# A change to a kernel

A Trainium2 kernel in Tile. Each change is traced through the code before it is run; then its result is given, and at the end why.

## The inputs

The reference program's inputs, by name, type and shape:

~~~text
L0_attn_x: float32 [8, 512, 256]
L0_attn_conv_w: float32 [256, 1, 3]
L0_attn_maa_x: float32 [256]
L0_attn_maa_w: float32 [256]
L0_attn_maa_k: float32 [256]
L0_attn_maa_v: float32 [256]
L0_attn_maa_r: float32 [256]
L0_attn_maa_g: float32 [256]
L0_attn_maa_w1: float32 [256, 160]
L0_attn_maa_w2: float32 [5, 32, 256]
L0_attn_time_decay: float32 [256]
L0_attn_decay_w1: float32 [256, 64]
L0_attn_decay_w2: float32 [64, 256]
L0_attn_Wr: float32 [256, 256]
L0_attn_Wk: float32 [256, 256]
L0_attn_Wv: float32 [256, 256]
L0_attn_Wg: float32 [256, 256]
L0_attn_Wo: float32 [256, 256]
L0_attn_ln_w: float32 [256]
L0_attn_ln_b: float32 [256]
L0_attn_gate_w: float32 [256, 256]
L0_attn_gate_b: float32 [256]
L0_ffn_Wg: float32 [8, 256]
L0_ffn_W1: float32 [8, 704, 256]
L0_ffn_W2: float32 [8, 704, 256]
L0_ffn_W3: float32 [8, 256, 704]
L1_attn_norm1_w: float32 [256]
L1_attn_norm2_w: float32 [256]
L1_attn_g_wq: float32 [256, 256]
L1_attn_g_kv_down: float32 [256, 64]
L1_attn_g_k_up: float32 [64, 64]
L1_attn_g_v_up: float32 [64, 64]
L1_attn_g_wo: float32 [256, 256]
L1_attn_l_wq: float32 [256, 256]
L1_attn_l_wk: float32 [256, 64]
L1_attn_l_wv: float32 [256, 64]
L1_attn_l_wo: float32 [256, 256]
L1_ffn_router_w: float32 [16, 256]
L1_ffn_correction_bias: float32 [16]
L1_ffn_gate_w: float32 [16, 256, 64]
L1_ffn_up_w: float32 [16, 256, 64]
L1_ffn_down_w: float32 [16, 64, 256]
L1_ffn_shared_gate_w: float32 [512, 256]
L1_ffn_shared_up_w: float32 [512, 256]
L1_ffn_shared_down_w: float32 [256, 512]
~~~

## The kernel

This version passes the check below. Parts that the changes do not touch are left out, as marked.

~~~python
from contextlib import ExitStack
import numpy as np
import concourse.bass as bass
import concourse.tile as tile
from concourse import mybir
from concourse._compat import with_exitstack
F32 = mybir.dt.float32
I32 = mybir.dt.int32
AF = mybir.ActivationFunctionType
ALU = mybir.AluOpType
AX = mybir.AxisListType
PSUM = bass.MemoryType.PSUM
DRAM = bass.MemoryType.DRAM
ENG = mybir.EngineType
PINNED = {ENG.PE, ENG.DVE, ENG.Activation, ENG.SP}
P = 128
B, T, D = 8, 512, 256
NC = D // P
NT = T // P
H = 16
HD = 16
PAD = 2
E0, H0 = 8, 704
NJ0 = H0 // P
CH = 256
NS = CH // P
TOP0 = 2
NCH = B * T * TOP0 // CH + E0 - 1
NSLOT = NCH * CH
NTT = B * NT
# ... lines 31 to 38 left out
FMAX = float(np.finfo(np.float32).max)
VECS = (
    "conv0", "conv1", "conv2", "maa_x", "maa_w", "maa_k", "maa_v", "maa_r", "maa_g",
    "time_decay", "ln_w", "ln_b", "gate_b", "norm1_w", "norm2_w",
)
VEC = {n: i for i, n in enumerate(VECS)}
_C = {}
# ... lines 46 to 52 stand in the diff
    _C[_n] = (_at, _at + _w)
    _at += _w
NCONST = _at
FIRST_L1 = _C["tri16"][0]
def constants():
    f = np.float32
    p, q = np.arange(P)[:, None], np.arange(P)[None, :]
    out = np.zeros((P, NCONST), f)
    def put(name, a):
        lo, hi = _C[name]
        out[:, lo:hi] = np.broadcast_to(np.asarray(a, f).reshape(-1, hi - lo), (P, hi - lo))
    put("ident", p == q)
    put("take", np.arange(32 + 24)[None, :] == 24 + p // HD)
    block = (p % 8 == q % 8).astype(f) / HD
    put("mean", block)
    put("center", (p == q).astype(f) - block)
    for name, n in (("tri8", E0), ("tri16", E1), ("tri4", G1)):
        put(name, np.arange(n)[None, :] < np.arange(n)[:, None])
# ... lines 71 to 77 stand in the diff
    put("band", (gap >= 0) & (gap < WIN))
    for s, base in (("g", 1000000.0), ("l", 10000.0)):
        inv = f(1.0) / f(base) ** (np.arange(0, HD, 2, dtype=f) / f(HD))
        ang = np.arange(T, dtype=f)[:, None] * inv[None, :]
        cos = np.repeat(np.cos(ang), 2, axis=1)
        sin = np.stack([-np.sin(ang), np.sin(ang)], axis=-1).reshape(T, HD)
        for name, a in ((f"cos_{s}", cos), (f"sin_{s}", sin)):
            put(name, a.reshape(NT, P, HD).transpose(1, 0, 2).reshape(P, NT * HD))
    return out
def by_value():
    row = np.arange(D)
    c, g, s, hh = row // P, row % P // 32, row % 32 // 8, row % 8
    return c * P + hh * HD + 4 * s + g
def bc(ap, axis, n):
    shape = list(ap.shape)
    shape.insert(axis, n)
    return ap.unsqueeze(axis).to_broadcast(shape)
def tokens(x):
    return x.rearrange("(n p) d -> p n d", p=P)
def then(*gens):
    for gen in gens:
        yield from gen
class Turns:
    def __init__(self):
        self.running = []
    def add(self, *gens):
        self.running += gens
    def turn(self):
        for gen in list(self.running):
            if next(gen, self) is self:
                self.running.remove(gen)
    def finish(self):
        while self.running:
            self.turn()
@with_exitstack
def two_layers(ctx: ExitStack, tc: tile.TileContext, a: dict, out: bass.AP):
    nc = tc.nc
    vec_e, act_e, pool_e, pe = nc.vector, nc.scalar, nc.gpsimd, nc.tensor
    const = ctx.enter_context(tc.tile_pool(name="const", bufs=1))
    stream = ctx.enter_context(tc.tile_pool(name="stream", bufs=1, space=DRAM))
    small = ctx.enter_context(tc.tile_pool(name="small", bufs=2))
    hold = ctx.enter_context(tc.tile_pool(name="hold", bufs=1))
    shares_at = ctx.enter_context(tc.tile_pool(name="shares", bufs=3, space=DRAM))
    def held(i, shape, name):
        return hold.tile(shape, F32, tag=f"held{i}", name=name)
    cst = const.tile([P, FIRST_L1], F32, name="cst")
    act_e.dma_start(cst, a["cst"][:, :FIRST_L1])
    C = {n: cst[:, lo:hi] for n, (lo, hi) in _C.items() if hi <= FIRST_L1}
# ... lines 126 to 135 left out
        C[n] = cstr[:, _C[n][0] - first1 : _C[n][1] - first1]
    def V(name, c):
        return vecs[:, VEC[name], c : c + 1]
    vec_e.tensor_scalar(
        vecs[:, VEC["conv1"], :], vecs[:, VEC["conv1"], :], 1.0, None, ALU.subtract
    )
    after = [stream.tile([T, D], F32, name=f"after{b}", tag=f"after{b}") for b in range(B)]
    outs = stream.tile([NSLOT, D], F32, name="outs")
    slot = [const.tile([P, NTT], I32, name=f"slot{i}", tag=f"slot{i}") for i in range(2)]
    wslot = [const.tile([P, NTT], F32, name=f"wslot{i}", tag=f"wslot{i}") for i in range(2)]
    mhalf = const.tile([P, NT * (H + KVH)], F32, name="mhalf")
    pool_e.memset(mhalf, -0.5)
    geps = const.tile([P, 1], F32, name="geps")
    vec_e.memset(geps, 1e-05 * 8.0**2)
    def rsqrt(o, x, n):
        pool_e.tensor_tensor(o, x, mhalf[:, :n], ALU.pow)
    def layer_norm(dst, src, tag):
        st = small.tile([P, NT, 6], F32, tag="bnst", name=f"bnst_{tag}")
        mv = small.tile([P, NT, 2], F32, tag="bnmv", name=f"bnmv_{tag}")
        for t in range(NT):
            vec_e.bn_stats(st[:, t, :], src[:, t, :])
            vec_e.bn_aggr(mv[:, t, :], st[:, t, :])
# ... lines 158 to 163 stand in the diff
            )
    def chosen(dst, s, n, k, tri, temp, tag):
        rows = s.shape[1]
        gt = temp([P, rows, n, n], f"gt{n}", f"gt{n}_{tag}")
        eq = temp([P, rows, n, n], f"eq{n}", f"eq{n}_{tag}")
        other, own = bc(s, 2, n), bc(s, 3, n)
        vec_e.tensor_tensor(gt, other, own, ALU.is_gt)
        vec_e.tensor_tensor(eq, other, own, ALU.is_equal)
        vec_e.tensor_tensor(
            eq.rearrange("p r i j -> p r (i j)"), eq.rearrange("p r i j -> p r (i j)"),
            bc(tri, 1, rows), ALU.mult,
# ... lines 175 to 177 left out
        vec_e.tensor_scalar(dst, dst, float(k), None, ALU.is_lt)
    def transposed(bank, src, name):
        out = []
        for c in range(NC):
            ps = bank(f"{name}{c}")
# ... lines 183 to 188 left out
    done = set()
    def until(*what):
        while what not in done:
            yield
    own = {}
    place_of = {}
    def entry(b):
        if b >= 3:
            yield from until("out", b - 3)
        bank, temp = place_of["bank"], place_of["temp"]
        acc = held(b % 3, [P, NT, D], f"acc{b}")
        nc.sync.dma_start(acc, tokens(after[b]))
        for half in range(2):
            ys = []
            for t in range(2 * half, 2 * half + 2):
                n = b * NT + t
                for i in range(2):
                    y = temp([P, D], "y0", f"y0_{n}_{i}", 4)
                    pool_e.indirect_dma_start(
                        out=y, out_offset=None, in_=outs,
                        in_offset=bass.IndirectOffsetOnAxis(ap=slot[i][:, n : n + 1], axis=0),
                    )
                    ys.append((t, n, i, y))
            yield
            yield
            for t, n, i, y in ys:
                vec_e.scalar_tensor_tensor(
                    acc[:, t, :], y, wslot[i][:, n : n + 1], acc[:, t, :], ALU.mult, ALU.add
# ... lines 217 to 236 stand in the diff
        pss = transposed(bank, x, f"x_{b}")
        yield
        xT = held(6 + b % 2, [P, NC, T], f"xT_{b}")
        for c in range(NC):
            act_e.copy(xT[:, c, :], pss[c])
        own[b] = acc, x, xT
        done.add(("x", b))
        yield
        ps = bank(f"lg_{b}")
        for t in range(NT):
            for c in range(NC):
                pe.matmul(
                    ps[:, t * E1 : (t + 1) * E1], xT[:, c, t * P : (t + 1) * P], rtw[:, c, :],
# ... lines 250 to 252 left out
        def rt(n, tag):
            return small.tile([P, NT, n], F32, tag=tag, name=f"{tag}_{b}", bufs=1)
        s, sb, sel = rt(E1, "rs"), rt(E1, "rsb"), rt(E1, "rsel")
# ... lines 256 to 282 left out
        ps = bank(f"cT_{b}")
# ... lines 284 to 292 left out
    with ExitStack() as l0:
        l0.enter_context(tc.manual_schedule(engines=PINNED))
        keep = l0.enter_context(tc.tile_pool(name="keep0", bufs=1))
        rw = l0.enter_context(tc.tile_pool(name="rw", bufs=1))
        side = ExitStack()
        ew = side.enter_context(tc.tile_pool(name="ew", bufs=2, side="right"))
        hpool = side.enter_context(tc.tile_pool(name="h0", bufs=4, side="right"))
        ex = side.enter_context(tc.tile_pool(name="ex", bufs=2, side="right"))
        dram = l0.enter_context(tc.tile_pool(name="dram", bufs=2, space=DRAM))
        ps_gu = l0.enter_context(tc.tile_pool(name="ps_gu", bufs=4, space=PSUM))
        ps_rw = l0.enter_context(tc.tile_pool(name="ps_rw", bufs=2, space=PSUM))
        ps_e = l0.enter_context(tc.tile_pool(name="ps_e", bufs=1, space=PSUM))
        ps_s = l0.enter_context(tc.tile_pool(name="ps_s", bufs=1, space=PSUM))
        wmix = keep.tile([P, 6, NC, D], F32, name="wmix")
        act_e.dma_start(wmix, a["wmix"])
        m1w = keep.tile([P, NC, 160], F32, name="m1w")
        act_e.dma_start(m1w, a["maa_w1"])
        m2a = keep.tile([P, D], F32, name="m2a")
        act_e.dma_start(m2a, a["maa_w2"][0:P])
        m2b = keep.tile([96, D], F32, name="m2b")
        act_e.dma_start(m2b[64:, :], a["maa_w2"][P : P + 32])
        dw1 = keep.tile([P, NC, 64], F32, name="dw1")
        act_e.dma_start(dw1, a["decay_w1"])
        dw2 = keep.tile([64, D], F32, name="dw2")
# ... lines 317 to 335 stand in the diff
                ps = ps_gu.tile([P, T], F32, tag="gu", name=f"xt_{b}_{c}")
                for t in range(NT):
                    pe.transpose(
                        ps[:, t * P : (t + 1) * P], xn[:, t, c * P : (c + 1) * P], ident
                    )
                t = rw.tile([P, T], F32, tag="kv", name=f"xT_{b}_{c}", bufs=4)
                act_e.copy(t, ps)
# ... lines 343 to 349 stand in the diff
                        ps[:, t * E0 : (t + 1) * E0], xT[c][:, t * P : (t + 1) * P], wg0[:, c, :],
                        start=c == 0, stop=c == NC - 1,
                    )
            yield
# ... lines 354 to 362 stand in the diff
                return x.rearrange("p t e -> p (t e)")
            n = NTT * E0
            one = tmp([P, P], "one", "gn")
            vec_e.memset(one, 1.0)
# ... lines 367 to 372 stand in the diff
                out=flat(upto), data0=C["fresh"], data1=flat(cnt), initial=0.0,
                op0=ALU.mult, op1=ALU.add,
            )
            nf = T * B // CH
            over = tmp([P, E0, nf], "over", "gn")
            vec_e.tensor_tensor(over, bc(upto[:, :, NTT - 1], 2, nf), bc(C["full"], 1, E0), ALU.is_gt)
            ch, chto = tmp([P, E0], "ch"), tmp([P, E0], "chto")
            vec_e.tensor_reduce(ch, over, AX.X, ALU.add)
            vec_e.tensor_tensor_scan(
# ... lines 382 to 393 stand in the diff
            vec_e.tensor_tensor(upto, upto, bc(chto, 2, NTT), ALU.add)
            pos = tmp([P, NTT, E0], "pos", "gn")
            vec_e.tensor_tensor(
                pos, ps[:, 0, :].rearrange("p (t e) -> p t e", e=E0),
                upto.rearrange("p e t -> p t e"), ALU.add,
            )
            at, low, high = tmp([P, NTT, E0], "at", "gt8"), tmp([P, NTT], "low"), tmp([P, NTT], "high")
            vec_e.tensor_scalar(at, pos, -1.0, float(NSLOT), ALU.mult, ALU.add)
            vec_e.tensor_tensor(at, at, pick0, ALU.mult)
            vec_e.tensor_reduce(low, at, AX.X, ALU.max)
            vec_e.tensor_scalar(low, low, -1.0, float(NSLOT), ALU.mult, ALU.add)
            vec_e.tensor_copy(slot[0], low)
# ... lines 406 to 428 stand in the diff
                out=w, out_offset=None, in_=of,
                in_offset=bass.IndirectOffsetOnAxis(ap=wrow[:, i : i + 1], axis=0),
            )
# ... lines 432 to 440 stand in the diff
            for c in range(NC):
                for n in range(NS):
                    pe.transpose(
                        ps[:, c, n * P : (n + 1) * P], xs[:, n, c * P : (c + 1) * P], ident
                    )
# ... lines 446 to 452 stand in the diff
                wd = weights(i, "wdn", a["w0_dn"], DN0, 1)
                xT = ex.tile([P, NC, CH], F32, tag="xT", name=f"xsT_{i}", bufs=1)
                act_e.copy(xT, xps)
                if i + 1 < NCH:
                    nxt = weights(i + 1, "wgu", a["w0_gu"], GU0, 2)
                    xs = load_slots(i + 1)
                yield
                def hidden(o, at):
                    for c in range(NC):
                        pe.matmul(
                            o, w[:, at + c * P : at + (c + 1) * P], xT[:, c, :],
                            start=c == 0, stop=c == NC - 1,
                        )
                hs = [hpool.tile([P, 2, CH], F32, tag="h", name=f"h_{i}_{j}") for j in range(3)]
                def product(j, g, u):
                    n = 2 - j // 2
                    vec_e.tensor_tensor(hs[j][:, :n, :], hs[j][:, :n, :], u[:, :n, :], ALU.mult)
                    if n == 1:
                        o = hs[j][64:, 1, :]
                        vec_e.tensor_tensor(o, o, g[64:, 1, :], ALU.mult)
                last = None
                for j in range(3):
                    g = ps_gu.tile([P, 2, CH], F32, tag="gu", name=f"g_{i}_{j}")
# ... lines 476 to 480 left out
                    u = ps_gu.tile([P, 2, CH], F32, tag="gu", name=f"u_{i}_{j}")
# ... lines 482 to 487 left out
                    last = g, u
                    yield
                if i + 1 < NCH:
                    ps = turned(i + 1, xs)
                product(2, *last)
                yield
                y = ps_gu.tile([P, NS, D], F32, tag="gu", name=f"y_{i}")
                for n in range(NS):
                    for j in range(NJ0 + 1):
                        lo = 64 * (j == NJ0)
                        pe.matmul(
                            y[:, n, :], hs[j // 2][lo:, j % 2, n * P : (n + 1) * P],
                            wd[lo:, j * D : (j + 1) * D], start=j == 0, stop=j == NJ0,
                        )
                        if j % 3 == 2:
                            yield
                ys = ex.tile([P, NS, D], F32, tag="ys", name=f"ys_{i}", bufs=1)
                act_e.copy(ys, y)
                pool_e.dma_start(
                    outs[i * CH : (i + 1) * CH].rearrange("(n p) d -> p n d", p=P), ys
# ... lines 508 to 529 stand in the diff
                        ps, wmix[:, w, c, co * P : (co + 1) * P], xs[c],
# ... lines 531 to 580 stand in the diff
                            pe.matmul(ps, m2a[rows, cols], t5a[rows, :], start=True, stop=True)
                        else:
                            pe.matmul(ps, m2b[64:, cols], t5b, start=True, stop=True)
# ... lines 584 to 667 stand in the diff
            kv = rw.tile([P, NV, T], F32, tag="kv", name=f"kv{c}{vg}_{b}", bufs=4)
# ... lines 669 to 675 stand in the diff
            todo = [(b, c, vg) for b in range(B) for c in range(NC) for vg in range(STEPS)]
            kvs = {todo[0]: spread(*todo[0])}
            late = []
            for n, (b, c, vg) in enumerate(todo):
                if c == vg == 0:
# ... lines 681 to 688 stand in the diff
                if len(late) == 2:
                    for sums in late:
                        sums()
# ... lines 692 to 698 stand in the diff
                    vec_e.tensor_tensor_scan(
                        out=kv[:, i, :], data0=qc, data1=kv[:, i, :], initial=0.0,
                        op0=ALU.mult, op1=ALU.add,
                    )
                    vec_e.tensor_tensor_scan(
                        out=kv[:, i, ::-1], data0=dc[:, ::-1], data1=kv[:, i, ::-1],
# ... lines 705 to 707 left out
                vec_e.tensor_tensor(kv, kv, bc(rc, 1, NV), ALU.mult)
                def sums(b=b, c=c, vg=vg, kv=kv, y=y, z=z, x=x):
                    for i in range(NV):
                        r0, at = (vg * NV + i) % 4 * 32, (vg * NV + i) // 4
                        pe.matmul(
                            y[r0 : r0 + 32, :], C["take"][:, 24 - 8 * at : 56 - 8 * at],
                            kv[:, i, :], start=at == 0, stop=at == 3, skip_group_check=True,
                        )
                    if vg == STEPS - 1:
                        turns.add(ending(b, c, y, z, x))
                late.append(sums)
                yield
# ... lines 720 to 726 stand in the diff
            vec_e.tensor_tensor(yg, sig[:, c, :], y, ALU.mult)
            yield
            yc = ps_e.tile([P, T], F32, tag="e", name=f"yc{c}_{b}")
            pe.matmul(yc, C["center"], yg, start=True, stop=True)
            yield
            sq = rw.tile([P, T], F32, tag="gn", name=f"sq{c}_{b}", bufs=2)
            act_e.activation(sq, yc, AF.Square)
            zc = z[:, c, :]
            act_e.copy(zc, yc)
            yield
            var = ps_rw.tile([P, NT, 8], F32, tag="rw", name=f"var{c}_{b}")
            for t in range(NT):
                pe.matmul(
                    var[:, t, :], sq[:, t * P : (t + 1) * P], C["mean"][:, :8],
# ... lines 741 to 743 left out
            sd = rw.tile([P, NT, 8], F32, tag="sd", name=f"sd{c}_{b}")
            act_e.activation(sd, var, AF.Sqrt, bias=geps)
# ... lines 746 to 751 left out
            rs = ps_rw.tile([P, T], F32, tag="rw", name=f"rs{c}_{b}")
# ... lines 753 to 757 left out
            vec_e.tensor_scalar(zc, zc, V("ln_w", c), V("ln_b", c), ALU.mult, ALU.add)
            pool_e.tensor_tensor(zc, zc, g[:, c, :], ALU.mult)
# ... lines 760 to 762 left out
            made.pop(b)
            yield
            for t in range(0, NT, 2):
                ps = ps_e.tile([P, 2, D], F32, tag="e", name=f"o{t}_{b}")
# ... lines 767 to 771 left out
                        )
                yield
                vec_e.tensor_tensor(x[:, t : t + 2, :], x[:, t : t + 2, :], ps, ALU.add)
            yield
            yield
            nc.sync.dma_start(tokens(after[b]), x)
# ... lines 778 to 798 stand in the diff
            yield
            act_e.dma_start(cstr, a["cst"][:, first1:last1])
            act_e.dma_start(rtw, a["router_w"])
            act_e.dma_start(cbias, a["correction_bias"].to_broadcast([P, E1]))
            tag_of = {
                "y0": ("xf", 4), "gt4": ("t5a", 1), "eq4": ("th", 1), "gt16": ("dx", 1),
                "eq16": ("xnT", 1), "cT": ("xf", 4),
            }
            place_of["bank"] = lambda name: ps_gu.tile([P, T], F32, tag="gu", name=name)
            place_of["temp"] = lambda shape, tag, name, bufs=1: rw.tile(
                shape, F32, tag=tag_of[tag][0], name=name, bufs=tag_of[tag][1]
            )
            turns.add(entry(0))
            for _ in range(6):
                yield
            for name, of, shape in (
                ("gq", "g_wq", [P, NC, D]), ("go", "g_wo", [P, NC, D]),
                ("lqkv", "l_wqkv", [P, NC, D + P]),
            ):
                W[name] = pool.tile(shape, F32, name=name)
                act_e.dma_start(W[name], a[of])
                yield
            for j in range(NF1):
                w1.append(pool.tile([P, 3, D], F32, name=f"w1_{j}", tag=f"w1_{j}"))
                act_e.dma_start(w1[j], a["w1"][j])
                yield
        W, w1 = {}, []
# ... lines 826 to 832 stand in the diff
        turns.finish()
    with ExitStack() as l1:
        l1.enter_context(tc.manual_schedule(engines=PINNED))
        keep = l1.enter_context(tc.tile_pool(name="keep1", bufs=1))
        at = l1.enter_context(tc.tile_pool(name="at", bufs=1))
# ... lines 838 to 840 left out
        cst1 = keep.tile([P, NCONST - last1], F32, name="cst1")
        act_e.dma_start(cst1, a["cst"][:, last1:])
        for n, (lo, hi) in _C.items():
            if lo >= last1:
                C[n] = cst1[:, lo - last1 : hi - last1]
        gq, go, lqkv = W["gq"], W["go"], W["lqkv"]
        gdown = keep.tile([P, NC, 64], F32, name="gdown")
        act_e.dma_start(gdown, a["g_kv_down"])
        gup = keep.tile([64, P], F32, name="gup")
        act_e.dma_start(gup, a["g_up"])
        lo_w = keep.tile([P, NC, D], F32, name="lo_w")
# ... lines 852 to 854 left out
        def bank(name):
            return ps_w.tile([P, T], F32, tag="w", name=name)
        place_of["bank"] = bank
        place_of["temp"] = lambda shape, tag, name, bufs=1: at.tile(
            shape, F32, tag={"gt4": "gt16", "eq4": "eq16"}.get(tag, tag), name=name, bufs=bufs
        )
        def rms_scale(sq, name):
            rs = at.tile([P, NT], F32, tag=f"rms{name[0]}", name=f"rms_{name}", bufs=3)
# ... lines 863 to 879 left out
        def heads_of(n):
# ... lines 881 to 884 left out
            xg = at.tile([P, NC, T], F32, tag="xg", name=f"xg_{name}")
            if window:
# ... lines 887 to 890 left out
                pss = transposed(bank, x, f"xl_{b}")
# ... lines 892 to 894 left out
                rs = rms_scale(sq, name)
                yield
            else:
                yield from until("x", b)
                x, xT = own[b][1:3]
# ... lines 900 to 904 left out
                rs = rms_scale(sq, name)
# ... lines 906 to 920 left out
            last = []
            for t in range(NT + 2):
# ... lines 923 to 934 left out
                if t % 2 == 0 and t:
# ... lines 936 to 944 left out
                    last = last[2:]
# ... lines 946 to 986 left out
            pss = transposed(bank, qn, f"qT_{name}")
            yield
            out = []
            for i in range(3):
# ... lines 991 to 997 left out
                if i < 2:
                    pss = transposed(bank, kpad[:, :, i, :], f"kT{i}_{name}")
# ... lines 1000 to 1066 left out
        def divided(n, c, odd, att, o):
# ... lines 1068 to 1088 left out
            pss = transposed(bank, att, f"attT_{name}")
# ... lines 1090 to 1096 left out
            pss = []
# ... lines 1098 to 1113 left out
            acc = own[b][0]
# ... lines 1115 to 1176 left out
        turns = Turns()
# ... lines 1178 to 1181 left out
        for _ in attentions(turns):
# ... lines 1183 to 1191 left out
    def experts(gate, up, down):
        def cut(w, lo, hi):
            return w[:, lo:hi].reshape(E0, hi - lo, NC, P).transpose(0, 3, 2, 1)
        parts = []
        for j in range(NJ0):
            for w in (gate, up):
                parts.append(cut(w, j * P, (j + 1) * P).reshape(E0, P, D))
        half = [cut(w, NJ0 * P, H0) for w in (gate, up)]
        parts.append(np.concatenate(half, axis=3).reshape(E0, P, D))
        d = np.zeros((E0, NJ0 + 1, P, D), np.float32)
        dT = down.transpose(0, 2, 1)
        d[:, :NJ0] = dT[:, : NJ0 * P].reshape(E0, NJ0, P, D)
        d[:, NJ0, 64:] = dT[:, NJ0 * P :]
        dn = d.transpose(0, 2, 1, 3).reshape(E0 * P, DN0)
        return np.concatenate(parts, axis=2).reshape(E0 * P, GU0), dn
# ... lines 1207 to 1219 left out
    gu, dn = experts(f0["W1"], f0["W2"], f0["W3"])
# ... lines 1221 to 1268 left out
~~~

## The check

Each version is built for the chip and then run in the instruction-level simulator with its race detector on. The run must end, and the outputs must be finite and agree with the reference within bounds. A version can fail by a data race, a semaphore race, a deadlock, NaN or inf, wrong values, a read of memory that it has not written, or a refusal by the build. The simulator fills memory that was never written with NaN and refuses most reads of bytes that still belong to an earlier tile. Tile gives a tile its slot at its first write; tiles of one tag take their slots in the order in which the code first writes them, while other ready work may be reordered; a deadlock over slots is found when the kernel is built.

## Change 1, to the kernel above

~~~diff
--- before.py
+++ after.py
@@ -46,7 +46,7 @@
 _at = 0
 for _n, _w in (
     ("ident", P), ("take", 32 + 24), ("mean", P), ("center", P), ("tri8", E0 * E0),
-    ("before", P), ("fresh", E0 * NTT), ("full", T * B // CH), ("chunk", NCH), ("part", 1),
+    ("before", P), ("fresh", E0 * NTT), ("full", T * B // CH), ("count", P), ("part", 1),
     ("tri16", E1 * E1), ("tri4", G1 * G1), ("causal", P), ("band", P + WIN),
     ("cos_g", NT * HD), ("sin_g", NT * HD), ("cos_l", NT * HD), ("sin_l", NT * HD),
 ):
@@ -71,7 +71,7 @@
     put("before", p < q)
     put("fresh", np.arange(E0 * NTT)[None, :] % NTT != 0)
     put("full", np.arange(T * B // CH)[None, :] * CH)
-    put("chunk", np.arange(NCH)[None, :])
+    put("count", np.arange(P)[None, :])
     put("part", p)
     put("causal", p <= q)
     gap = np.arange(P + WIN)[None, :] - p
@@ -158,6 +158,7 @@
         rs = small.tile([P, NT], F32, tag="bnrs", name=f"bnrs_{tag}")
         vec_e.tensor_scalar(rs, mv[:, :, 1], 1e-05, None, ALU.add)
         rsqrt(rs, rs, NT)
+        yield
         for t in range(NT):
             vec_e.tensor_scalar(
                 dst[:, t, :], src[:, t, :], mv[:, t, 0:1], rs[:, t : t + 1], ALU.subtract, ALU.mult
@@ -217,20 +218,7 @@
                 )
         yield
         x = held(3 + b % 3, [P, NT, D], f"x1_{b}")
-        st = small.tile([P, NT, 6], F32, tag="bnst", name=f"bnst_b{b}")
-        mv = small.tile([P, NT, 2], F32, tag="bnmv", name=f"bnmv_b{b}")
-        for t in range(NT):
-            vec_e.bn_stats(st[:, t, :], acc[:, t, :])
-            vec_e.bn_aggr(mv[:, t, :], st[:, t, :])
-        rs = small.tile([P, NT], F32, tag="bnrs", name=f"bnrs_b{b}")
-        vec_e.tensor_scalar(rs, mv[:, :, 1], 1e-05, None, ALU.add)
-        rsqrt(rs, rs, NT)
-        yield
-        for t in range(NT):
-            vec_e.tensor_scalar(
-                x[:, t, :], acc[:, t, :], mv[:, t, 0:1], rs[:, t : t + 1],
-                ALU.subtract, ALU.mult,
-            )
+        yield from layer_norm(x, acc, f"b{b}")
         yield
         if b >= 2:
             yield from until("ffn", b - 2)
@@ -317,19 +305,15 @@
         act_e.dma_start(dw2, a["decay_w2"])
         routes = rw.tile([P, 2, NTT, E0], F32, tag="z", name="routes")
         score, pick0 = routes[:, 0], routes[:, 1]
-        slots = dram.tile([NSLOT, D], F32, name="slots", bufs=1)
+        normed = dram.tile([B * T, D], F32, name="normed", bufs=1)
         lines = [dram.tile([D, T], F32, name=f"xnT{b}", tag=f"xnT{b}", bufs=1) for b in range(B)]
         xns = [held(b, [P, NT, D], f"xn{b}") for b in range(B)]
-        def clear_slots():
-            zero = rw.tile([P, D], F32, tag="t5a", name="zero")
-            vec_e.memset(zero, 0.0)
-            n = NSLOT // P
-            nc.sync.dma_start(slots.rearrange("(p n) d -> p n d", p=P), bc(zero, 1, n))
         def temp0(shape, tag, name, bufs=1):
             return rw.tile(shape, F32, tag=tag, name=name, bufs=bufs)
         def norm_and_route(b):
             xn = xns[b]
-            layer_norm(xn, xn, f"a{b}")
+            yield from layer_norm(xn, xn, f"a{b}")
+            nc.sync.dma_start(tokens(normed[b * T : (b + 1) * T]), xn)
             yield
             xT = []
             for c in range(NC):
@@ -343,7 +327,7 @@
                 act_e.dma_start(lines[b][c * P : (c + 1) * P], t)
                 xT.append(t)
             yield
-            ps = ps_rw.tile([P, T], F32, tag="rw", name=f"sc_{b}")
+            ps = (ps_e, ps_s)[b % 2].tile([P, T], F32, tag=("e", "ys")[b % 2], name=f"sc_{b}")
             for t in range(NT):
                 for c in range(NC):
                     pe.matmul(
@@ -354,9 +338,14 @@
             s = score[:, b * NT : (b + 1) * NT, :]
             vec_e.tensor_copy(s.rearrange("p n e -> p (n e)"), ps[:, : NT * E0])
             chosen(pick0[:, b * NT : (b + 1) * NT, :], s, E0, TOP0, C["tri8"], temp0, f"a{b}")
+            routed.append(b)
             yield
         wrow = keep.tile([P, NCH], I32, name="wrow")
+        whose = keep.tile([P, NCH * NS], I32, name="whose")
+        routed = []
         def place():
+            while len(routed) < B:
+                yield
             def tmp(shape, name, tag=None):
                 return rw.tile(shape, F32, tag=tag or name, name=name, bufs=2 if tag == "gn" else 1)
             def flat(x):
@@ -367,6 +356,7 @@
             ps = ps_gu.tile([P, 2, n], F32, tag="gu", name="ranks")
             pe.matmul(ps[:, 0, :], C["before"], flat(pick0), start=True, stop=True)
             pe.matmul(ps[:, 1, :], one, flat(pick0), start=True, stop=True)
+            yield
             cnt, upto = tmp([P, E0, NTT], "cnt", "gt8"), tmp([P, E0, NTT], "upto", "eq8")
             vec_e.tensor_copy(cnt, ps[:, 1, :].rearrange("p (t e) -> p e t", e=E0))
             vec_e.tensor_tensor_scan(
@@ -382,12 +372,13 @@
                 out=chto, data0=one[:, :E0], data1=ch, initial=0.0, op0=ALU.mult, op1=ALU.add
             )
             past = tmp([P, NCH, E0], "past", "x")
-            vec_e.tensor_tensor(past, bc(C["chunk"], 2, E0), bc(chto, 1, NCH), ALU.is_ge)
+            vec_e.tensor_tensor(past, bc(C["count"][:, :NCH], 2, E0), bc(chto, 1, NCH), ALU.is_ge)
             own = tmp([P, NCH], "own")
             vec_e.tensor_reduce(own, past, AX.X, ALU.add)
             vec_e.tensor_scalar(own, own, float(E0 - 1), float(P), ALU.min, ALU.mult)
             vec_e.tensor_scalar(own, own, C["part"], None, ALU.add)
             vec_e.tensor_copy(wrow, own)
+            yield
             vec_e.tensor_tensor(chto, chto, ch, ALU.subtract)
             vec_e.tensor_scalar(chto, chto, float(CH), None, ALU.mult)
             vec_e.tensor_tensor(upto, upto, cnt, ALU.subtract)
@@ -406,23 +397,59 @@
             vec_e.tensor_tensor(at, pos, pick0, ALU.mult)
             vec_e.tensor_reduce(high, at, AX.X, ALU.max)
             vec_e.tensor_copy(slot[1], high)
+            yield
             vec_e.tensor_tensor(at, pos, bc(high, 2, E0), ALU.is_equal)
             vec_e.tensor_tensor(at, at, pick0, ALU.mult)
             vec_e.tensor_tensor(pos, pick0, at, ALU.subtract)
             for w, of in zip(wslot, (pos, at)):
                 vec_e.tensor_tensor(of, of, score, ALU.mult)
                 vec_e.tensor_reduce(w, of, AX.X, ALU.add)
-        def scatter():
-            for n in range(NTT):
-                for i in range(2):
-                    put = pool_e.indirect_dma_start(
-                        out=slots,
-                        out_offset=bass.IndirectOffsetOnAxis(ap=slot[i][:, n : n + 1], axis=0),
-                        in_=xns[n // NT][:, n % NT, :], in_offset=None,
-                    )
-                    tc.declare_no_dep(put.ins, group="scatter", query=mybir.DependencyQuery.ANY_SYNC, reason="slots are disjoint")
-                    tc.add_to_no_dep_group("scatter", put.ins)
-                yield
+        def turn_round():
+            n2 = NCH * NS
+            parts = rw.tile([P, 5, NTT], F32, tag="x", name="parts")
+            low, high, number = parts[:, 0:2], parts[:, 2:4], parts[:, 4]
+            low, high = [[w[:, i] for i in range(2)] for w in (low, high)]
+            whole = rw.tile([P, NTT], I32, tag="th", name="whole")
+            for i in range(2):
+                vec_e.tensor_scalar(whole, slot[i], P - 1, None, ALU.bitwise_and)
+                vec_e.tensor_copy(low[i], whole)
+                vec_e.tensor_scalar(whole, slot[i], 7, None, ALU.arith_shift_right)
+                vec_e.tensor_copy(high[i], whole)
+            vec_e.tensor_scalar(
+                number, C["count"][:, :NTT], float(P), C["part"], ALU.mult, ALU.add
+            )
+            yield
+            inv = ps_e.tile([P, n2], F32, tag="e", name="inv")
+            last = None
+            for k in range(NTT // 4 + 1):
+                if last:
+                    for j in range(4):
+                        for i in range(2):
+                            pe.matmul(
+                                inv, last[0][:, i, j, :], last[1][:, i, j, :],
+                                start=k == 1 and i + j == 0,
+                                stop=k == NTT // 4 and (i, j) == (1, 3),
+                            )
+                    last = None
+                if k < NTT // 4:
+                    ls = held(k % 4, [P, 2, 4, P], f"ls{k}")
+                    hs = held(4 + k % 4, [P, 2, 4, n2], f"hs{k}")
+                    for i in range(2):
+                        for o, of in ((ls, low), (hs, high)):
+                            n = o.shape[3]
+                            vec_e.tensor_tensor(
+                                o[:, i], bc(of[i][:, 4 * k : 4 * k + 4], 2, n),
+                                bc(C["count"][:, :n], 1, 4), ALU.is_equal,
+                            )
+                    for j in range(4):
+                        n = 4 * k + j
+                        act_e.activation(
+                            hs[:, :, j, :], hs[:, :, j, :], AF.Copy, scale=number[:, n : n + 1]
+                        )
+                    last = ls, hs
+                yield
+            vec_e.tensor_copy(whose, inv)
+            yield
         def weights(i, name, of, n, bufs):
             w = ew.tile([P, n], F32, tag=name, name=f"{name}_{i}", bufs=bufs)
             pool_e.indirect_dma_start(
@@ -432,9 +459,12 @@
             return w
         def load_slots(i):
             xs = ex.tile([P, NS, D], F32, tag="xs", name=f"xs_{i}", bufs=2)
-            pool_e.dma_start(
-                xs, slots[i * CH : (i + 1) * CH].rearrange("(n p) d -> p n d", p=P)
-            )
+            for n in range(NS):
+                at = i * NS + n
+                pool_e.indirect_dma_start(
+                    out=xs[:, n, :], out_offset=None, in_=normed,
+                    in_offset=bass.IndirectOffsetOnAxis(ap=whose[:, at : at + 1], axis=0),
+                )
             return xs
         def turned(i, xs):
             ps = ps_gu.tile([P, NC, CH], F32, tag="gu", name=f"xsT_{i}")
@@ -446,7 +476,10 @@
             return ps
         def experts():
             nxt = weights(0, "wgu", a["w0_gu"], GU0, 2)
-            ps = turned(0, load_slots(0))
+            xs = load_slots(0)
+            for _ in range(3):
+                yield
+            ps = turned(0, xs)
             yield
             for i in range(NCH):
                 w, xps = nxt, ps
@@ -508,22 +541,19 @@
                 )
         made = {}
         def projections(b):
-            xnT = rw.tile([P, NC, T + 2 * PAD], F32, tag="xnT", name=f"xnT_{b}")
-            pool_e.memset(xnT[:, :, 0:PAD], 0.0)
-            pool_e.memset(xnT[:, :, PAD + T :], 0.0)
-            nc.sync.dma_start(
-                xnT[:, :, PAD : PAD + T], lines[b].rearrange("(c p) t -> p c t", p=P)
-            )
-            xT = [xnT[:, c, PAD : PAD + T] for c in range(NC)]
-            for _ in range(3):
-                yield
-            def shifted(c, s):
-                return xnT[:, c, PAD + s : PAD + s + T]
+            first = b == 0
+            made[b] = {}
             def big(tag, bufs=2):
                 return rw.tile([P, NC, T], F32, tag=tag, name=f"{tag}_{b}", bufs=bufs)
             def bank(name):
                 return ps_rw.tile([P, T], F32, tag="rw", name=f"{name}_{b}")
-            def project(w, xs, co, name):
+            def other_bank(name):
+                return ps_gu.tile([P, T], F32, tag="gu", name=f"{name}_{b}") if first else bank(name)
+            def mix(name, i, other=False):
+                if other and first:
+                    return held(i, [P, T], f"{name}_{b}")
+                return rw.tile([P, T], F32, tag="xf", name=f"{name}_{b}", bufs=4)
+            def project(w, xs, co, name, bank=bank):
                 ps = bank(name)
                 for c in range(NC):
                     pe.matmul(
@@ -531,50 +561,27 @@
                         start=c == 0, stop=c == NC - 1,
                     )
                 return ps
+            def projected(xs, w, name, bank=bank):
+                pss = []
+                for co in range(NC):
+                    pss.append(project(w, xs, co, f"{name}{co}", bank))
+                    yield
+                return big(name), pss
+            xnT = rw.tile([P, NC, T + 2 * PAD], F32, tag="xnT", name=f"xnT_{b}")
+            xT = [xnT[:, c, PAD : PAD + T] for c in range(NC)]
             dx = big("dx", 1)
-            for c in range(NC):
-                o = dx[:, c, :]
-                vec_e.tensor_scalar(o, xT[c], V("conv1", c), None, ALU.mult)
-                vec_e.scalar_tensor_tensor(o, shifted(c, -1), V("conv0", c), o, ALU.mult, ALU.add)
-                vec_e.scalar_tensor_tensor(o, shifted(c, 1), V("conv2", c), o, ALU.mult, ALU.add)
-                yield
             dxs = [dx[:, c, :] for c in range(NC)]
-            sig = big("sig")
-            pss = []
-            for co in range(NC):
-                pss.append(project(5, dxs, co, f"gate{co}"))
-                yield
-            for co in range(NC):
-                act_e.activation(sig[:, co, :], pss[co], AF.Sigmoid, bias=V("gate_b", co))
-            xxx = []
-            for c in range(NC):
-                t = rw.tile([P, T], F32, tag="xf", name=f"xxx{c}_{b}", bufs=4)
-                vec_e.scalar_tensor_tensor(t, dxs[c], V("maa_x", c), xT[c], ALU.mult, ALU.add)
-                xxx.append(t)
             t5a = rw.tile([P, T], F32, tag="t5a", name=f"t5a_{b}")
             th = rw.tile([96, T], F32, tag="th", name=f"th_{b}")
             t5b = th[64:, :]
-            yield
-            both = ((t5a, 0, 0, P), (t5b, P, 64, 96))
-            pss = []
-            for _, lo, r0, r1 in both:
-                ps = bank(f"t5{lo}")
-                for c in range(NC):
-                    pe.matmul(
-                        ps[r0:r1, :], m1w[:, c, lo : lo + r1 - r0], xxx[c],
-                        start=c == 0, stop=c == NC - 1,
-                    )
-                pss.append(ps)
-                yield
-            for (t5, _, r0, r1), ps in zip(both, pss):
-                act_e.activation(t5, ps[r0:r1, :], AF.Tanh)
-            yield
-            def mixed(*fs):
+            def shifted(c, s):
+                return xnT[:, c, PAD + s : PAD + s + T]
+            def mixed(*fs, other=False):
                 xs = {f: [] for f in fs}
                 for c in range(NC):
                     pss = []
                     for f in fs:
-                        ps = bank(f"m{f}{c}")
+                        ps = (other_bank if other else bank)(f"m{f}{c}")
                         cols = slice(c * P, (c + 1) * P)
                         if f < 4:
                             rows = slice(32 * f, 32 * f + 32)
@@ -584,84 +591,125 @@
                         pss.append(ps)
                     yield
                     for f, ps in zip(fs, pss):
-                        t = rw.tile([P, T], F32, tag="xf", name=f"xf{f}{c}_{b}", bufs=4)
+                        t = mix(f"xf{f}{c}", 2 * c + (f != fs[0]), other)
                         vec_e.scalar_tensor_tensor(
                             t, ps, V("maa_" + "wkvrg"[f], c), dxs[c], ALU.add, ALU.mult
                         )
-                        (vec_e if b < 2 else pool_e).tensor_tensor(t, t, xT[c], ALU.add)
+                        pool_e.tensor_tensor(t, t, xT[c], ALU.add)
                         xs[f].append(t)
                 yield
                 yield
                 return [xs[f] for f in fs]
-            def projected(xs, w, name):
+            def inputs():
+                pool_e.memset(xnT[:, :, 0:PAD], 0.0)
+                pool_e.memset(xnT[:, :, PAD + T :], 0.0)
+                nc.sync.dma_start(
+                    xnT[:, :, PAD : PAD + T], lines[b].rearrange("(c p) t -> p c t", p=P)
+                )
+                for _ in range(3):
+                    yield
+                for c in range(NC):
+                    o = dx[:, c, :]
+                    vec_e.tensor_scalar(o, xT[c], V("conv1", c), None, ALU.mult)
+                    for s, n in ((-1, "conv0"), (1, "conv2")):
+                        vec_e.scalar_tensor_tensor(o, shifted(c, s), V(n, c), o, ALU.mult, ALU.add)
+                    yield
+                xxx = []
+                for c in range(NC):
+                    t = mix(f"xxx{c}", c)
+                    vec_e.scalar_tensor_tensor(t, dxs[c], V("maa_x", c), xT[c], ALU.mult, ALU.add)
+                    xxx.append(t)
+                yield
+                both = ((t5a, 0, 0, P), (t5b, P, 64, 96))
+                pss = []
+                for _, lo, r0, r1 in both:
+                    ps = bank(f"t5{lo}")
+                    for c in range(NC):
+                        pe.matmul(
+                            ps[r0:r1, :], m1w[:, c, lo : lo + r1 - r0], xxx[c],
+                            start=c == 0, stop=c == NC - 1,
+                        )
+                    pss.append(ps)
+                    yield
+                for (t5, _, r0, r1), ps in zip(both, pss):
+                    act_e.activation(t5, ps[r0:r1, :], AF.Tanh)
+                yield
+                done.add(("inputs", b))
+            def values():
+                yield from until("inputs", b)
+                sig, pss = yield from projected(dxs, 5, "sig")
+                for co in range(NC):
+                    act_e.activation(sig[:, co, :], pss[co], AF.Sigmoid, bias=V("gate_b", co))
+                xv, xk = yield from mixed(2, 1)
+                v, pss = yield from projected(xv, 2, "v")
+                for co in range(NC):
+                    act_e.copy(v[:, co, :], pss[co])
+                vd = dram.tile([D, T], F32, tag="vd", name=f"vd_{b}")
+                act_e.dma_start(vd.rearrange("(c p) t -> p c t", p=P), v)
+                yield
+                k, pss = yield from projected(xk, 1, "k")
+                for co in range(NC):
+                    act_e.mul(k[:, co, :], pss[co], -1.0)
+                made[b].update(vd=vd, sig=sig, k=k)
+                done.add(("keys", b))
+                yield
+            def decays():
+                yield from until("inputs", b)
+                d = rw.tile([P, NC, T + 1], F32, tag="d", name=f"d_{b}", bufs=2)
+                vec_e.memset(d[:, :, T:], 0.0)
+                dT = d[:, :, :T]
+                xw, xr = yield from mixed(0, 3, other=True)
+                ps = other_bank("dw")
+                for c in range(NC):
+                    pe.matmul(ps[:64, :], dw1[:, c, :], xw[c], start=c == 0, stop=c == NC - 1)
+                yield
+                act_e.activation(th[:64, :], ps[:64, :], AF.Tanh)
+                r, pss = yield from projected(xr, 0, "r", other_bank)
+                for co in range(NC):
+                    act_e.copy(r[:, co, :], pss[co])
                 pss = []
                 for co in range(NC):
-                    pss.append(project(w, xs, co, f"{name}{co}"))
-                    yield
-                return big(name), pss
-            xv, xk = yield from mixed(2, 1)
-            v, pss = yield from projected(xv, 2, "v")
-            for co in range(NC):
-                act_e.copy(v[:, co, :], pss[co])
-            vd = dram.tile([D, T], F32, tag="vd", name=f"vd_{b}")
-            act_e.dma_start(vd.rearrange("(c p) t -> p c t", p=P), v)
-            yield
-            k, pss = yield from projected(xk, 1, "k")
-            for co in range(NC):
-                act_e.mul(k[:, co, :], pss[co], -1.0)
-            yield
-            d = rw.tile([P, NC, T + 1], F32, tag="d", name=f"d_{b}", bufs=2)
-            vec_e.memset(d[:, :, T:], 0.0)
-            dT = d[:, :, :T]
-            xw, xr = yield from mixed(0, 3)
-            ps = bank("dw")
-            for c in range(NC):
-                pe.matmul(ps[:64, :], dw1[:, c, :], xw[c], start=c == 0, stop=c == NC - 1)
-            yield
-            act_e.activation(th[:64, :], ps[:64, :], AF.Tanh)
-            r, pss = yield from projected(xr, 0, "r")
-            for co in range(NC):
-                act_e.copy(r[:, co, :], pss[co])
-            pss = []
-            for co in range(NC):
-                pss.append(bank(f"w{co}"))
-                pe.matmul(
-                    pss[co], dw2[:, co * P : (co + 1) * P], th[:64, :], start=True, stop=True
-                )
-            yield
-            for co in range(NC):
-                act_e.activation(dT[:, co, :], pss[co], AF.Exp, bias=V("time_decay", co))
-            act_e.activation(dT, dT, AF.Exp, scale=-1.0)
-            yield
-            q = rw.tile([P, NC, T + 1], F32, tag="v", name=f"q_{b}", bufs=2)
-            vec_e.tensor_scalar(q, d, 1.0, -1e-12, ALU.subtract, ALU.min)
-            vec_e.scalar_tensor_tensor(q, d, 1.0, q, ALU.add, ALU.mult)
-            yield
-            near = [
-                rw.tile([P, T], F32, tag="xf", name=f"near{c}_{b}", bufs=4) for c in range(NC)
-            ]
-            for c in range(NC):
-                act_e.activation(near[c], q[:, c, :T], AF.Ln, scale=-1.0)
-            for c in range(NC):
-                act_e.activation(near[c], near[c], AF.Exp, scale=-1.0)
-            yield
-            dq = big("dq")
-            for c in range(NC):
-                vec_e.tensor_tensor(dq[:, c, :], q[:, c, :T], near[c], ALU.mult)
-                vec_e.scalar_tensor_tensor(
-                    dq[:, c, :], dq[:, c, :], 2.0, near[c], ALU.add, ALU.mult
-                )
-            yield
-            vec_e.scalar_tensor_tensor(dq, dq, -1.0, q[:, :, 1:], ALU.mult, ALU.mult)
-            vec_e.tensor_tensor(dq, dq, dT, ALU.mult)
-            yield
-            vec_e.tensor_tensor(k, k, q[:, :, 1:], ALU.mult)
-            yield
-            (xg,) = yield from mixed(4)
-            g, pss = yield from projected(xg, 3, "g")
-            for co in range(NC):
-                act_e.activation(g[:, co, :], pss[co], AF.Silu)
-            made[b] = vd, sig, k, d, dq, r, g
+                    pss.append(other_bank(f"w{co}"))
+                    pe.matmul(
+                        pss[co], dw2[:, co * P : (co + 1) * P], th[:64, :], start=True, stop=True
+                    )
+                yield
+                for co in range(NC):
+                    act_e.activation(dT[:, co, :], pss[co], AF.Exp, bias=V("time_decay", co))
+                act_e.activation(dT, dT, AF.Exp, scale=-1.0)
+                yield
+                q = rw.tile([P, NC, T + 1], F32, tag="v", name=f"q_{b}", bufs=2)
+                vec_e.tensor_scalar(q, d, 1.0, -1e-12, ALU.subtract, ALU.min)
+                vec_e.scalar_tensor_tensor(q, d, 1.0, q, ALU.add, ALU.mult)
+                yield
+                near = [mix(f"near{c}", 4 + c, True) for c in range(NC)]
+                for c in range(NC):
+                    act_e.activation(near[c], q[:, c, :T], AF.Ln, scale=-1.0)
+                for c in range(NC):
+                    act_e.activation(near[c], near[c], AF.Exp, scale=-1.0)
+                yield
+                dq = big("dq")
+                for c in range(NC):
+                    vec_e.tensor_tensor(dq[:, c, :], q[:, c, :T], near[c], ALU.mult)
+                    vec_e.scalar_tensor_tensor(
+                        dq[:, c, :], dq[:, c, :], 2.0, near[c], ALU.add, ALU.mult
+                    )
+                yield
+                vec_e.scalar_tensor_tensor(dq, dq, -1.0, q[:, :, 1:], ALU.mult, ALU.mult)
+                vec_e.tensor_tensor(dq, dq, dT, ALU.mult)
+                yield
+                yield from until("keys", b)
+                k = made[b]["k"]
+                vec_e.tensor_tensor(k, k, q[:, :, 1:], ALU.mult)
+                made[b].update(d=d, dq=dq, r=r)
+                done.add(("scans", b))
+                yield
+                (xg,) = yield from mixed(4)
+                g, pss = yield from projected(xg, 3, "g")
+                for co in range(NC):
+                    act_e.activation(g[:, co, :], pss[co], AF.Silu)
+                made[b]["g"] = g
+            return inputs(), values(), decays()
         NV = 2
         STEPS = P // (P // HD) // NV
         def spread(b, c, vg):
@@ -669,7 +717,7 @@
             for hh in range(P // HD):
                 row = c * P + hh * HD + vg * NV
                 nc.sync.dma_start(
-                    kv[hh * HD : (hh + 1) * HD], bc(made[b][0][row : row + NV, :], 0, HD)
+                    kv[hh * HD : (hh + 1) * HD], bc(made[b]["vd"][row : row + NV, :], 0, HD)
                 )
             return kv
         def scans(turns):
@@ -681,8 +729,8 @@
                     x = rw.tile([P, NT, D], F32, tag="x", name=f"x_{b}")
                     z = rw.tile([P, NC, T], F32, tag="z", name=f"z_{b}")
                     if b + 1 < B:
-                        turns.add(projections(b + 1))
-                _, _, k, d, dq, r, _ = made[b]
+                        turns.add(then(*projections(b + 1)))
+                k, d, dq, r = (made[b][n] for n in ("k", "d", "dq", "r"))
                 dc, qc, kc, rc = d[:, c, 1:], dq[:, c, :], k[:, c, :], r[:, c, :]
                 kv = kvs.pop((b, c, vg))
                 vec_e.tensor_tensor(kv, kv, bc(kc, 1, NV), ALU.mult)
@@ -692,7 +740,7 @@
                     late = []
                 if vg == 0:
                     y = ps_s.tile([P, T], F32, tag="ys", name=f"ys{c}_{b}")
-                if n + 1 < len(todo) and (todo[n + 1][0] in made):
+                if n + 1 < len(todo) and ("keys", todo[n + 1][0]) in done:
                     kvs[todo[n + 1]] = spread(*todo[n + 1])
                 yield
                 for i in range(NV):
@@ -720,7 +768,7 @@
             for sums in late:
                 sums()
         def ending(b, c, y, z, x):
-            _, sig, _, _, _, _, g = made[b]
+            sig, g = made[b]["sig"], made[b]["g"]
             if c == 0:
                 nc.sync.dma_start(x, tokens(a["x"][b]))
             yg = rw.tile([P, T], F32, tag="gn", name=f"yg{c}_{b}", bufs=2)
@@ -778,21 +826,15 @@
         for b in range(B):
             nc.sync.dma_start(xns[b], tokens(a["x"][b]))
         turns = Turns()
-        first = projections(0)
+        start, values, decays = projections(0)
+        beside = [start, values, decays]
         for b in range(B):
             turns.add(norm_and_route(b))
+            if 1 <= b < 7:
+                turns.add(beside[{1: 0, 2: 2, 3: 1, 4: 2, 5: 1, 6: 2}[b]])
             turns.turn()
-            if b == 1:
-                turns.add(first)
-                turns.turn()
-                clear_slots()
-            elif b in (2,3):
-                turns.add(first)
+        while ("scans", 0) not in done:
             turns.turn()
-        for _ in range(3):
-            turns.turn()
-        place()
-        turns.finish()
         def begin():
             side.close()
             pool = ctx.enter_context(tc.tile_pool(name="w1", bufs=1, side="right"))
@@ -826,7 +868,7 @@
         def last():
             turns.add(begin())
             yield
-        slot_work = then(scatter(), experts(), last())
+        slot_work = then(place(), turn_round(), experts(), last())
         turns.add(slot_work)
         for _ in scans(turns):
             turns.turn()
~~~

### Trace

1. Hunks in order.
- `_C`: `("chunk", NCH)` becomes `("count", P)`, with its values in `constants()`. `cst` grows from NCH = 8·512·2/256 + 7 = 39 columns to 128 here, which is 356 bytes.
- `layer_norm` gains a `yield` after `rsqrt` and becomes a generator. `entry` calls it by `yield from`.
- `slots` and `clear_slots` go; `normed` (DRAM, [4096, 256]) arrives. `norm_and_route` stores `xn` there on SP.
- The score bank moves from `ps_rw` to `ps_e`/`ps_s`. `routed` and `whose` are new.
- `place` becomes a generator that waits on `routed`. `scatter` is replaced by `turn_round`, using tags x and th, held0 to held7 and bank `inv`.
- `load_slots` gathers rows of `normed` through `whose`. `experts` waits three turns before its first `turned`.
- `projections` is split into `inputs`, `values` and `decays`, tied by `done`. For b = 0, `decays` uses held0 to held5 and `ps_gu`.
- `made[b]` becomes a dict; `scans` and `ending` read it by name.
- The start-up loop runs one `turns.turn()` per batch instead of two or more, then loops until `("scans", 0)`.

2. The constant. The old `C["chunk"]` is read as `C["count"][:, :NCH]`, the same 39 values. `C["count"][:, :NTT]` takes 32 columns, and `[:, :n]` takes 128 or 78, all within 128. `FIRST_L1` follows `tri16`, so "count" still lies in `cst`. This closes.

3. `layer_norm` as a generator. Both printed callers use `yield from`, so no call is dropped silently. The new yield divides `norm_and_route(b)` into these steps:
- step 1: statistics and `rsqrt`;
- step 2: normalisation and the SP store to `normed`;
- step 3: transposes, `act_e.copy(t, ps)` and `act_e.dma_start(lines[b][c * P : (c + 1) * P], t)`;
- step 4: score matmuls;
- step 5: `chosen` and `routed.append(b)`.

4. The start-up loop by hand. `turn()` advances each entry of `running` once, in the order added. At b = 0, `running` is [norm0], and norm0 does step 1.
At b = 1 the code adds norm1 and then `beside[0]`, which is `start`, the `inputs()` generator of batch 0. In that turn norm0 does step 2 and stops at the yield after the store to `normed`. Then norm1 does step 1, and `inputs` takes its first step.
At b = 2, norm0 does step 3. This is the first turn in which any line writes `lines[0]`.

5. What does the first step of `inputs` do? It runs two `pool_e.memset` calls on the padding and then `nc.sync.dma_start(xnT[:, :, PAD : PAD + T], lines[b].rearrange("(c p) t -> p c t", p=P))`. Only after that comes `for _ in range(3): yield`. So the load of `lines[0]` is traced in turn 1 and its first write in turn 2.

6. Can anything earlier write `lines[0]`? It is `dram.tile([D, T], F32, name=f"xnT{b}", tag=f"xnT{b}", bufs=1)`, with its own tag and one buffer. The printed writer is the `act_e.dma_start` of step 3. The lines between `xT = []` and `xT.append(t)` are printed in full and hold no other write and no yield.
Before the change the loop made two turns per batch and `layer_norm` did not yield. norm0 therefore reached its `lines[0]` store in the second turn of b = 0, before `first` was added at b = 1.

7. Can scheduling repair the order? Dependencies come from access history in trace order. The load in turn 1 has no earlier writer to depend on, and the later store is ordered after it as a write after a read. SP is in `PINNED`, so the load follows the eight `xns` loads and the first `normed` store in its queue. Nothing makes it wait for the ACT store. Here a read comes before the tile's first write. The finding is a read of never-written DRAM on every schedule.

8. Do the held slots reused by batch 0 deadlock? `inputs` starts at turn 1, and its yields are 3 + 2 + 1 + 2 + 1 = 9, so `done` gains `("inputs", 0)` in turn 10. `decays` writes held0 to held3 only after that. norm7 starts at turn 7 and its transposes are at turn 9, so the last reader of any `xn` is already traced. This closes.

9. Is every key of `made` present in time? The start-up loop leaves only after `("scans", 0)`, which follows `until("keys", b)`; `vd`, `k`, `d`, `dq` and `r` are all set by then.
For a later batch the chain takes 9 + 12 + 13 = 34 yields to "scans". The old projections took about 41 before `made[b]` was set, and `spread` needed that by the last step of the previous batch. The new chain is shorter. `g` follows six yields later, while `ending` comes after at least eight scan steps. This closes.

10. `turn_round`. `inv` is [128, 78] fp32, 312 bytes in one bank. The matmuls run for k = 1 to 8, with start only at k = 1, i = j = 0 and stop at k = 8, (1, 3), which is one group over the same columns. The Trainium skill's PSUM page has the first matmul clear the bits and the rest accumulate, which fits.
The largest `ls` is 2·4·128·4 = 4096 bytes, equal to a held tile [128, 4, 256]; `hs` is 2496 bytes. Slots rotate by k % 4, and the matmuls on group k−1 are traced before group k+3 is written.
Empty slots give 0 in `whose`, so they gather row 0, which is valid data in `normed`. Token numbers reach 4095, exact in fp32.

11. `place` and its temporaries. It waits for eight entries of `routed`; norm7 reaches step 5 at turn 11, so the wait ends. The tile `parts` takes tag x after `past`, and `x_0` is written only in `ending`, about eight scan steps later. `whole` takes tag th some turns before `th_1` is written. These close.

12. Weighing. One fault is found, certain on every schedule: in turn 1 `inputs` loads `lines[0]`, and the only printed writer runs in turn 2. NaN further on would be its consequence, since that data feeds `xnT` and `dx`. It is not an unordered race, because the later store is ordered behind the load. The forecast is a failure by a read of memory not yet written, at the first `lines[0]` load.

Verdict before the run: it reads memory that it has not written, or goes out of bounds (chance of passing: 4 in 100).

### Result

The version produced NaN or inf.

~~~text
NonfiniteError: xnT0_140 has 131072 nan elements, 100%
~~~

## Trying a fix

Steps 5 to 7 found this. xnT0_140 is the DRAM tile lines[0], and its 131072 elements are D·T = 256·512, 100% unwritten. The load in inputs must be traced after both stores; a done mark keeps the new interleaving and guards every batch.

~~~diff
--- before.py
+++ after.py
@@ -327,4 +327,5 @@
                 act_e.dma_start(lines[b][c * P : (c + 1) * P], t)
                 xT.append(t)
+            done.add(("lines", b))
             yield
             ps = (ps_e, ps_s)[b % 2].tile([P, T], F32, tag=("e", "ys")[b % 2], name=f"sc_{b}")
@@ -602,4 +603,5 @@
                 return [xs[f] for f in fs]
             def inputs():
+                yield from until("lines", b)
                 pool_e.memset(xnT[:, :, 0:PAD], 0.0)
                 pool_e.memset(xnT[:, :, PAD + T :], 0.0)
~~~

The mark is set in turn 2, where norm0 stands before inputs in the list, so the load then has a traced writer to wait for. Inputs end one turn later, at turn 11, still after norm7's transposes at turn 9. Later batches find the mark set. No tile or bank is added. The remaining risk is a fault hidden behind the NaN, in turn_round or the slot gathers; a pass is likely. Chance of passing: 80 in 100.

The patched version passed the check.

The run confirms the cause: the check passes once batch 0's `inputs` does its first work one turn later, after the stores to `lines[0]` are traced. The patch cures the fault, since the load is now traced behind the stores that it waits for; it was not run on a chip. Batch 0's padding memsets and later steps of `inputs` move back by one turn, and so do `values` and `decays`, which wait for it. Both added lines are needed. The lines of the start-up loop are unchanged, but it reaches `("scans", 0)` one turn later.

## Why change 1 failed

The rule that decides the case comes from the code: the generators' turns fix the trace order, and a load traced before its producer has nothing to wait for. Before the change, `layer_norm` had no yield and two turns ran at b = 0, so the store was traced before `first` was added.

A chip would load old HBM contents into batch 0 (not run). The Trainium skill's DMA page orders a dependent DMA only by the first one's completion semaphore, and here no earlier write exists.

The trace in hindsight. The forecast named the right read, and steps 4 to 6 decided it. The verdict expected a report of unwritten memory; the check reported the same read as NaN, because the simulator fills such memory with NaN.

Step 9 is false in "`g` follows six yields later": after `done.add(("scans", b))` come one yield, four in `mixed(4)` and two in `projected`, seven in all. The margin there survives, since `ending` is added after eight scan steps.

Step 6 is false in "two turns per batch": the old loop made three at b = 1. Its conclusion stands, since b = 0 had two.

These counts hold: 39 chunks, 34 yields to "scans", 41 in the old generator, and turn 10 for `("inputs", 0)` in the failing version, which the patched version moves to turn 11. The patched version keeps `turn_round`, `place` and the held slots, so its pass supports the conclusions of steps 8 to 11 in the simulator.

To carry over. When a change alters the turns in which generators take their steps, as by an added yield, by fewer turns in the driving loop or by a generator added earlier, recount whether each read of a shared tile is still traced after the write that it needs, including what a newly added generator does before its first yield.
